# A change to a kernel

A Trainium2 kernel in Tile. Each change is traced through the code before it is run; then its result is given, and at the end why.

## The inputs

The reference program's inputs, by name, type and shape:

~~~text
L0_attn_x: float32 [4, 512, 512]
L0_attn_Wq: float32 [512, 512]
L0_attn_bq: float32 [512]
L0_attn_Wk: float32 [512, 512]
L0_attn_bk: float32 [512]
L0_attn_Wv: float32 [512, 512]
L0_attn_bv: float32 [512]
L0_attn_Wo: float32 [512, 512]
L0_attn_bo: float32 [512]
L0_ffn_gate_cp: float32 [8134]
L0_ffn_up_cp: float32 [8134]
L0_ffn_down_cp: float32 [8134]
~~~

## The kernel

This version passes the check below.

~~~python
import math
from collections import deque
from contextlib import ExitStack
import numpy as np
import concourse.bass as bass
import concourse.tile as tile
from concourse import mybir
from concourse.masks import make_identity
from concourse._compat import with_exitstack
F32 = mybir.dt.float32
I32 = mybir.dt.int32
AF = mybir.ActivationFunctionType
ALU = mybir.AluOpType
PSUM = bass.MemoryType.PSUM
P = 128
B, S, D, H = 4, 512, 512, 16
HD = D // H
INTER = 2048
EPS = 1e-5
NB = D // P
NTT = B * NB
NG = 4
NHG = H // NG
NEG = -3.0e38
LAG = 3
BIG = 3.4e38
SLOPES = [2.0 ** (-8.0 / H * (h + 1)) for h in range(H)]
NSAMP = INTER * D
NCTRL = max(16, int(NSAMP / 128.9))
GRID = np.linspace(0.0, NCTRL - 1.0, NSAMP, dtype=np.float64)
SEG = np.clip(np.floor(GRID).astype(np.int64), 0, NCTRL - 2)
NCG = 8
NCD = 20
NRT = INTER // P
Q32 = 32
ND = 64
NI = 4
NW, NW4 = 11, 4
NST = NW4 + 1
LINKS = [(0, 0), (2, 1), (1, 0), (2, 2), (1, 1), (3, 2), (4, 3), (3, 3)]
def control_parts(rows, cols, nc):
    seg = SEG.reshape(rows, cols)
    f = GRID.reshape(rows, cols) - seg
    f2, f3 = f * f, f * f * f
    h = (
        0.5 * (-f + 2.0 * f2 - f3),
        0.5 * (2.0 - 5.0 * f2 + 3.0 * f3),
        0.5 * (f + 4.0 * f2 - 3.0 * f3),
        0.5 * (f3 - f2),
    )
    rel = seg - seg[:, :1]
    assert rel.min() >= 0 and rel.max() + 4 <= nc
    phi = np.zeros((rows, nc, cols))
    rr, cc = np.meshgrid(np.arange(rows), np.arange(cols), indexing="ij")
    for k in range(4):
        phi[rr, rel + k, cc] = h[k]
    points = np.clip(seg[:, :1] - 1 + np.arange(nc)[None, :], 0, NCTRL - 1)
    return phi, rel, points
def first_knots(rows, cols):
    start = GRID.reshape(rows, cols)[:, 0]
    return (np.floor(start) + 1.0 - start) / (GRID[1] - GRID[0])
def pieces(rel, knot, rows):
    late = (np.ptp(knot[rows]) > 64.0) & (knot[rows] < 64.0)
    return rel[rows] - late[:, None]
def mixed(piece):
    return np.nonzero(piece.max(axis=0) != piece.min(axis=0))[0]
def cubics(samples):
    s = np.asarray(samples, np.float64)
    half = max(0.5 * np.ptp(s), 1.0)
    v = np.vander((s - s.mean()) / half, min(4, len(s)), increasing=True)
    return np.linalg.qr(v)[0]
def runs(samples):
    s = np.sort(np.asarray(samples, np.int64))
    return np.split(s, np.nonzero(np.diff(s) != 1)[0] + 1) if len(s) else []
def matched(options, room):
    owner = {}
    def place(i, seen):
        for slot in ((r, k) for r in options[i] for k in range(room[r])):
            if slot not in seen:
                seen.add(slot)
                if slot not in owner or place(owner[slot], seen):
                    owner[slot] = i
                    return True
        return False
    for i in range(len(options)):
        place(i, set())
    got = np.full(len(options), -1)
    for (r, _), i in owner.items():
        got[i] = r
    return got
def down_groups(rel):
    knot = first_knots(D, INTER)
    order = np.argsort(knot, kind="stable")
    for shift in range(D):
        groups = np.roll(order, -shift).reshape(NB, P)
        quarter = np.full(INTER, -1)
        for r in range(NB):
            m = mixed(pieces(rel, knot, groups[r]))
            if (quarter[m] >= 0).any():
                break
            quarter[m] = r
        room = [INTER // NB - int((quarter == r).sum()) for r in range(NB)]
        free = np.nonzero(quarter < 0)[0]
        if len(free) != sum(room) or min(room) < 0:
            continue
        beside = [set(quarter[max(s - 1, 0) : s + 2].tolist()) - {-1} for s in free]
        got = matched([sorted(o) for o in beside], room)
        alone = free[got < 0]
        lack = [r for r in range(NB) if (got == r).sum() < room[r]]
        if len(alone) == NI and len(lack) == 1:
            quarter[free] = np.where(got < 0, lack[0], got)
            parts = [runs(np.setdiff1d(np.nonzero(quarter == r)[0], alone)) for r in range(NB)]
            if all(4 * len(p) <= ND for p in parts):
                return groups, quarter, alone
    raise AssertionError("no such groups")
def row_order(quarter):
    knot = first_knots(INTER, D)
    order = np.zeros((NRT, NB, Q32), np.int64)
    for r in range(NB):
        i = np.nonzero(quarter == r)[0]
        order[:, r] = i[np.argsort(knot[i], kind="stable")].reshape(NRT, Q32)
    return np.sort(order, axis=2).reshape(NRT, P)
def window(g, w):
    return min(max(8 * g + 129 * w - 1, 0), D - NW)
def row_tables(order):
    phi, rel, points = control_parts(INTER, D, NCG)
    knot = first_knots(INTER, D)
    piece = [pieces(rel, knot, order[g]) for g in range(NRT)]
    coef = np.zeros((NRT, P, NCG, 2 * Q32))
    stretch = np.zeros((P, len(LINKS), NRT * 4))
    for g in range(NRT):
        mix = mixed(piece[g])
        mine = phi[order[g]]
        at = {}
        for w in range(NW4):
            for e in range(NW):
                at[window(g, w) + e] = w // 2 * Q32 + w % 2 * NW + e
        assert all(s in at for s in mix)
        for s in mix:
            coef[g, :, :, at[s]] = mine[:, :, s]
        for r in runs(np.setdiff1d(np.arange(D), mix)):
            assert not np.diff(piece[g][0, r]).any()
            n = sum(window(g, w) + NW // 2 < r[0] for w in range(NW4))
            basis = cubics(r)
            whole = np.zeros((D, 4))
            whole[r, : basis.shape[1]] = basis
            for k in range(basis.shape[1]):
                part, row = divmod(k * NST + n, 2 * NST)
                coef[g, :, :, part * Q32 + 2 * NW + row] = mine[:, :, r] @ basis[:, k]
            for x, (s, q) in enumerate(LINKS):
                if s == n:
                    stretch[:, x, 4 * g : 4 * g + 4] = whole[q * P : (q + 1) * P]
                    whole[q * P : (q + 1) * P] = 0.0
            assert not whole.any()
    return coef, stretch, points[order]
def down_tables(groups, quarter, alone, order):
    phi, rel, points = control_parts(D, INTER, NCD)
    knot = first_knots(D, INTER)
    tile_of = np.zeros(INTER, np.int64)
    row_of = np.zeros(INTER, np.int64)
    for g in range(NRT):
        tile_of[order[g]] = g
        row_of[order[g]] = np.arange(P)
    basis = np.zeros((P, NRT, ND))
    moments = np.zeros((D, NCD, NB, ND))
    single_parts = np.zeros((D, NI, NCD))
    for r in range(NB):
        o = 0
        for run in runs(np.setdiff1d(np.nonzero(quarter == r)[0], alone)):
            c = cubics(run)
            for other in range(NB):
                if other != r:
                    g = groups[other]
                    assert not np.diff(pieces(rel, knot, g)[:, run], axis=1).any()
                    moments[g, :, r, o : o + c.shape[1]] = phi[g][:, :, run] @ c
            basis[row_of[run], tile_of[run], o : o + c.shape[1]] = c
            o += c.shape[1]
        assert o <= ND
    for r in range(NB):
        if r != quarter[alone[0]]:
            single_parts[groups[r]] = phi[groups[r]][:, :, alone].transpose(0, 2, 1)
    parts, ranges = [], []
    for c in range(NCD):
        values = np.stack(
            [
                phi[groups[r], c][:, order[:, r * Q32 : (r + 1) * Q32].reshape(-1)]
                for r in range(NB)
            ]
        ).reshape(NB, P, NRT, Q32)
        mom = moments[groups.reshape(-1), c].reshape(NB, P, NB, ND)
        both = []
        for a in (values, mom):
            hit = np.nonzero(a.any(axis=(0, 1, 2)))[0]
            lo, hi = int(hit[0]), int(hit[-1]) + 1
            both.append((lo, hi))
            parts.append(a[:, :, :, lo:hi].reshape(NB, P, -1))
        ranges.append(both)
    singles = single_parts[groups].transpose(1, 0, 2, 3)
    at = [(int(tile_of[s]), int(row_of[s])) for s in alone]
    return basis, np.concatenate(parts, axis=2), ranges, points[groups], singles, at
def query_scales():
    s = np.zeros((P, NHG), np.float32)
    for h in range(H):
        s[(h % NG) * HD : (h % NG + 1) * HD, h // NG] = 1.0 / math.sqrt(HD) / SLOPES[h]
    return s
def single(a):
    return np.ascontiguousarray(a.astype(np.float32))
GROUPS, _quarter, _alone = down_groups(control_parts(D, INTER, NCD)[1])
APART = int(_quarter[_alone[0]])
HORDER = GROUPS.reshape(-1)
ORDER = row_order(_quarter)
_coef, _stretch, ROW_POINTS = row_tables(ORDER)
_basis, _down, DOWN_RANGES, DOWN_POINTS, _singles, ALONE = down_tables(
    GROUPS, _quarter, _alone, ORDER
)
COEF = single(_coef.transpose(2, 1, 0, 3))
STRETCH, BASIS, DOWN = single(_stretch), single(_basis), single(_down)
SINGLES = single(_singles)
QSCALE = query_scales()
def moment_rows(k, r):
    if k == 0:
        pair = 2 - r // 2 * 2
        return [(pair, 0), (pair + 1, ND)]
    if r == APART:
        return [(r ^ 1, (r ^ 1) % 2 * ND)]
    return [(r ^ 1, 0), (-1, ND)]
def in_order(tc):
    last = {}
    for ins in list(tc.nc.cur_bb.bb.instructions):
        if ins.engine == mybir.EngineType.SP:
            continue
        if ins.engine in last:
            tc.add_manual_dep(
                ins,
                last[ins.engine],
                mybir.DependencyInfo(mybir.DependencyClass.NoSync, mybir.DependencyReason.DATA),
                reason="in order",
            )
        last[ins.engine] = ins.name
@with_exitstack
def block_kernel(
    ctx: ExitStack,
    tc: tile.TileContext,
    xT: bass.AP,
    cols: bass.AP,
    Wo: bass.AP,
    xp: bass.AP,
    Wqp: bass.AP,
    Wkp: bass.AP,
    Wvp: bass.AP,
    rowpts: bass.AP,
    downpts: bass.AP,
    coef: bass.AP,
    stretch: bass.AP,
    basis: bass.AP,
    singles: bass.AP,
    downtab: bass.AP,
    out: bass.AP,
):
    nc = tc.nc
    xpf = xp.rearrange("b s d -> (b s) d")
    keep = ctx.enter_context(tc.tile_pool(name="keep", bufs=1))
    dram = ctx.enter_context(tc.tile_pool(name="dram", bufs=1, space=bass.MemoryType.DRAM))
    mid = [dram.tile([P, S], F32, name=f"mid{j}") for j in range(NTT)]
    xnT = {}
    samples = [dram.tile([D + Q32, S], F32, name=f"samples{b}") for b in range(B)]
    moments = [dram.tile([NRT * 4 * NST, S], F32, name=f"moments{b}") for b in range(B)]
    feat = {0: keep.tile([P, 2, NB, S], F32, name="feat")}
    wT = keep.tile([P, NB, 4, P], F32, name="wT")
    dR = keep.tile([P, NRT, P], F32, name="dR")
    dM = keep.tile([P, 2, NB, P], F32, name="dM")
    basist = keep.tile([P, NRT, ND], F32, name="basist")
    gpt = keep.tile([P, 2, NRT, NCG], F32, name="gpt")
    dpt = keep.tile([P, NB, NCD], F32, name="dpt")
    stretcht = keep.tile([P, len(LINKS), NRT * 4], F32, name="stretcht")
    ident = keep.tile([P, P], F32, name="ident")
    make_identity(nc, ident)
    wp = ctx.enter_context(tc.tile_pool(name="woset", bufs=1))
    xpp = ctx.enter_context(tc.tile_pool(name="xp", bufs=1))
    ctp = ctx.enter_context(tc.tile_pool(name="ctxT", bufs=1))
    xtp = ctx.enter_context(tc.tile_pool(name="xt", bufs=3))
    wsb = {}
    def load_w(name, w, pool):
        wsb[name] = pool.tile([P, NB, D], F32, name=f"w{name}")
        nc.sync.dma_start(out=wsb[name], in_=w.rearrange("(c p) d -> p c d", p=P))
    bcol = wp.tile([P, 5, NHG], F32, name="bcol")
    bocol, qs = bcol[:, 3], bcol[:, 4]
    bqs = wp.tile([P, NHG], F32, name="bqs")
    dist = wp.tile([P, S], F32, name="dist")
    NC = NRT * Q32 + NB * ND
    wd = wp.tile([P, NB, NC], F32, name="wd")
    ctxT = {}
    def proj(b, r, pool, tag):
        xt = []
        def load():
            xt.append(xtp.tile([P, S], F32, name="xt"))
            nc.sync.dma_start(out=xt[0], in_=xT[b, r * P : (r + 1) * P, :])
        def go():
            ps = pool.tile([P, S], F32, name=tag)
            for c in range(NB):
                nc.tensor.matmul(
                    ps,
                    lhsT=wsb["o"][:, c, r * P : (r + 1) * P],
                    rhs=ctxT[b][:, c, :],
                    start=(c == 0),
                    stop=(c == NB - 1),
                )
            nc.vector.scalar_tensor_tensor(
                xt[0], ps, bocol[:, r : r + 1], xt[0], ALU.add, ALU.add
            )
            nc.sync.dma_start(out=mid[b * NB + r], in_=xt[0])
        return [load, go]
    def keep_samples(b):
        nc.sync.dma_start(out=samples[b][:D].rearrange("(c p) s -> p c s", p=P), in_=xnT[b])
    def stretch_moments(b):
        banks = [ps_m.tile([P, S], F32, name="mm") for _ in range(3)]
        place = {0: (0, 0), 2: (0, 1), 1: (1, 0), 3: (1, 1), 4: (2, 0)}
        seen = set()
        for x, (s, q) in enumerate(LINKS):
            k, half = place[s]
            nc.tensor.matmul(
                banks[k][half * 64 : (half + 1) * 64, :],
                lhsT=stretcht[:, x, :],
                rhs=xnT[b][:, q, :],
                start=(s not in seen),
                stop=(s in seen or s in (0, NST - 1)),
            )
            seen.add(s)
        rows = moments[b].rearrange("(m s) d -> s m d", s=NST)
        for k, ps in enumerate(banks):
            n = 64 if k == 2 else P
            o = xtp.tile([P, S], F32, name="out", bufs=2)
            if k == 1:
                nc.scalar.copy(o[:n], ps[:n])
            else:
                nc.vector.tensor_copy(o[:n], ps[:n])
            for s, (at, half) in place.items():
                if at == k:
                    nc.sync.dma_start(out=rows[s], in_=o[half * 64 : (half + 1) * 64])
    def load_feat(b):
        for j in range(NB):
            for w in range(NW4):
                to = feat[b][j * Q32 + w % 2 * NW : j * Q32 + (w % 2 + 1) * NW, w // 2]
                at = [window(NB * q + j, w) for q in range(NB)]
                lo, hi = 0, NB
                if at[1] - at[0] != Q32:
                    lo = 1
                if at[3] - at[2] != Q32:
                    hi = NB - 1
                for q in [*range(lo), *range(hi, NB)]:
                    nc.sync.dma_start(out=to[:, q], in_=samples[b][at[q] : at[q] + NW])
                rows = samples[b][at[lo] : at[lo] + (hi - lo) * Q32]
                nc.sync.dma_start(
                    out=to[:, lo:hi], in_=rows.rearrange("(q r) d -> r q d", r=Q32)[:NW]
                )
            rows = moments[b].rearrange("(q r) d -> r q d", q=NB)
            for part in range(2):
                nc.sync.dma_start(
                    out=feat[b][j * Q32 + 2 * NW : (j + 1) * Q32, part],
                    in_=rows[(2 * j + part) * 2 * NST : (2 * j + part + 1) * 2 * NST],
                )
    with ExitStack() as att:
        spl = att.enter_context(tc.tile_pool(name="spl", bufs=2))
        attw = att.enter_context(tc.tile_pool(name="attw", bufs=1))
        qkp = att.enter_context(tc.tile_pool(name="qk", bufs=2))
        vp = att.enter_context(tc.tile_pool(name="v", bufs=2))
        sp = att.enter_context(tc.tile_pool(name="soft", bufs=1))
        tp = att.enter_context(tc.tile_pool(name="turn", bufs=1))
        stat = att.enter_context(tc.tile_pool(name="stat", bufs=4))
        ps_s = att.enter_context(tc.tile_pool(name="ps_s", bufs=NG, space=PSUM))
        ps_c = att.enter_context(tc.tile_pool(name="ps_c", bufs=1, space=PSUM))
        ps_m = att.enter_context(tc.tile_pool(name="ps_m", bufs=3, space=PSUM))
        xpt = {}
        def load_x(b):
            xpt[b] = xpp.tile([P, NB, D], F32, name="xp")
            for t in range(NB):
                r = (b * NB + t) * P
                nc.sync.dma_start(out=xpt[b][:, t], in_=xpf[r : r + P, :])
        singlet = attw.tile([P, NB, NI, NCD], F32, name="singlet")
        wsingle = attw.tile([P, NB, NI], F32, name="wsingle")
        load_x(0)
        load_w("v", Wvp, attw)
        nc.sync.dma_start(out=bcol, in_=cols)
        load_w("q", Wqp, attw)
        load_w("k", Wkp, attw)
        nc.sync.dma_start(out=gpt, in_=rowpts)
        nc.sync.dma_start(out=dpt, in_=downpts)
        nc.sync.dma_start(out=stretcht, in_=stretch)
        nc.sync.dma_start(out=basist, in_=basis)
        nc.sync.dma_start(out=singlet, in_=singles)
        nc.gpsimd.iota(
            dist,
            pattern=[[1, S]],
            base=1 - S,
            channel_multiplier=0,
            allow_small_or_imprecise_dtypes=True,
        )
        nc.gpsimd.affine_select(
            out=dist[:, S - P :],
            in_=dist[:, S - P :],
            pattern=[[-1, P]],
            compare_op=ALU.is_ge,
            fill=NEG,
            base=0,
            channel_multiplier=1,
        )
        def row_weight_steps():
            w2 = dR.rearrange("p (w a) (t x) -> p w (a t) x", w=2, x=2 * Q32)
            room = wd.rearrange("p r n -> p (r n)")
            size = NRT * 2 * Q32
            spare = [
                feat[0].rearrange("p h c s -> p (h c s)")[:, k * size : (k + 1) * size]
                for k in range(3)
            ]
            temps = [room[:, :size], room[:, size : 2 * size]]
            shaped = lambda a: a.rearrange("p (t x) -> p t x", x=2 * Q32)
            tabs = {}
            def load(c):
                def go():
                    tabs[c] = shaped(spare[c % 3])
                    nc.sync.dma_start(out=tabs[c], in_=coef[c])
                return go
            def term(c, w):
                tmp = w2[:, w] if c == 0 else shaped(temps[w])
                def times():
                    g = gpt[:, w, :, c : c + 1].to_broadcast([P, NRT, 2 * Q32])
                    nc.vector.tensor_tensor(tmp, tabs[c], g, ALU.mult)
                def plus():
                    nc.vector.tensor_tensor(w2[:, w], w2[:, w], tmp, ALU.add)
                return [times, plus] if c else [times]
            def turn_rows(q):
                def go():
                    ps = ps_m.tile([P, 4, P], F32, name="mm")
                    for w in range(2):
                        for part in range(2):
                            for k in range(NB):
                                nc.tensor.matmul(
                                    ps[k * Q32 : (k + 1) * Q32, 2 * w + part, :],
                                    lhsT=w2[:, w, NB * q + k, part * Q32 : (part + 1) * Q32],
                                    rhs=ident,
                                    start=True,
                                    stop=True,
                                )
                    nc.scalar.copy(wT[:, q], ps)
                return go
            steps = [(0.0, load(0)), (0.0, load(1))]
            for c in range(NCG):
                if c + 2 < NCG:
                    steps.append((0.0, load(c + 2)))
                for w in range(2):
                    steps += [(1.2, half) for half in term(c, w)]
            return steps, [(1.0, turn_rows(q)) for q in range(NB)]
        sizes = [(NRT * (y[1] - y[0]), NB * (m[1] - m[0])) for y, m in DOWN_RANGES]
        offsets = np.cumsum([0] + [v + m for v, m in sizes])
        PER = 2
        widest = int(max(offsets[c + PER] - offsets[c] for c in range(0, NCD, PER)))
        def down_steps():
            tabs = {}
            def clear():
                nc.gpsimd.memset(wd, 0.0)
            def load(r, c):
                def go():
                    lo, hi = int(offsets[c]), int(offsets[c + PER])
                    tabs[r, c] = spl.tile([P, widest], F32, name="tab")
                    nc.sync.dma_start(out=tabs[r, c][:, : hi - lo], in_=downtab[r, :, lo:hi])
                return go
            def term(r, c):
                def go():
                    tab = tabs[r, c - c % PER]
                    at = int(offsets[c] - offsets[c - c % PER])
                    for part, n in enumerate(sizes[c]):
                        lo, hi = DOWN_RANGES[c][part]
                        cut = slice(0, NRT * Q32) if part == 0 else slice(NRT * Q32, NC)
                        groups = NRT if part == 0 else NB
                        w = wd[:, r, cut].rearrange("p (t x) -> p t x", t=groups)[:, :, lo:hi]
                        nc.vector.scalar_tensor_tensor(
                            w,
                            tab[:, at : at + n].rearrange("p (t x) -> p t x", t=groups),
                            dpt[:, r, c : c + 1],
                            w,
                            ALU.mult,
                            ALU.add,
                        )
                        at += n
                return go
            def turn_values(q):
                def go():
                    ps = ps_m.tile([P, NB, P], F32, name="mm")
                    for k in range(NB):
                        g = NB * q + k
                        for r in range(NB):
                            nc.tensor.matmul(
                                ps[r * Q32 : (r + 1) * Q32, k, :],
                                lhsT=wd[:, r, g * Q32 : (g + 1) * Q32],
                                rhs=ident,
                                start=True,
                                stop=True,
                            )
                    nc.scalar.copy(dR[:, NB * q : NB * (q + 1)], ps)
                return go
            def single_terms():
                cp = dpt.rearrange("p r (o c) -> p r o c", o=1).to_broadcast([P, NB, NI, NCD])
                nc.vector.tensor_tensor(singlet, singlet, cp, ALU.mult)
                nc.vector.tensor_reduce(
                    wsingle, singlet, axis=mybir.AxisListType.X, op=ALU.add
                )
            def turn_moments(k):
                def go():
                    ps = ps_m.tile([P, NB, P], F32, name="mm")
                    for r in range(NB):
                        m = wd[:, r, NRT * Q32 :].rearrange("p (t x) -> p t x", x=ND)
                        for src, lo in moment_rows(k, r):
                            w = wsingle[:, r, :] if src < 0 else m[:, src, :]
                            nc.tensor.matmul(
                                ps[lo : lo + w.shape[1], r, :],
                                lhsT=w,
                                rhs=ident,
                                start=True,
                                stop=True,
                            )
                    for r in range(NB):
                        for src, lo in moment_rows(k, r):
                            rows = slice(lo, lo + (NI if src < 0 else ND))
                            nc.scalar.copy(dM[rows, k, r], ps[rows, r])
                return go
            loads = [(r, c) for r in range(NB) for c in range(0, NCD, PER)]
            steps = [(0.0, clear), (0.0, load(*loads[0])), (0.0, load(*loads[1]))]
            for n, (r, c0) in enumerate(loads):
                steps += [(0.7, term(r, c)) for c in range(c0, c0 + PER)]
                if n + 2 < len(loads):
                    steps.append((0.0, load(*loads[n + 2])))
            steps.append((0.8, single_terms))
            steps += [(1.0, turn_values(q)) for q in range(NB)]
            return steps + [(1.0, turn_moments(k)) for k in range(2)]
        mean = wp.tile([P, NTT, 2], F32, name="mean")
        rstd = wp.tile([P, NTT], F32, name="rstd")
        variance, ready = {}, {}
        def stat_steps(b):
            r = rstd[:, b * NB : (b + 1) * NB]
            def moments_of(t):
                st = stat.tile([P, 6], F32, name="st")
                nc.vector.bn_stats(st, xpt[b][:, t])
                nc.vector.bn_aggr(mean[:, b * NB + t], st)
            def guess():
                variance[b] = var = stat.tile([P, NB], F32, name="var")
                nc.vector.tensor_scalar_add(var, mean[:, b * NB : (b + 1) * NB, 1], EPS)
                nc.vector.tensor_scalar(
                    r.bitcast(I32), var.bitcast(I32), -0.5, float(0x5F3759DF), ALU.mult, ALU.add
                )
            def better():
                nw = stat.tile([P, NB], F32, name="nw")
                nc.vector.tensor_tensor(nw, r, r, ALU.mult)
                nc.vector.tensor_tensor(nw, nw, variance[b], ALU.mult)
                nc.vector.tensor_scalar(nw, nw, -0.5, 1.5, ALU.mult, ALU.add)
                nc.vector.tensor_tensor(r, r, nw, ALU.mult)
            return [lambda t=t: moments_of(t) for t in range(NB)] + [guess] + 4 * [better]
        def first_stats(t0):
            r = rstd[:, t0 : t0 + 2]
            def moments_of(t):
                st = stat.tile([P, 6], F32, name="st")
                nc.vector.bn_stats(st, xpt[0][:, t])
                nc.vector.bn_aggr(mean[:, t], st)
            def root():
                variance[t0] = var = stat.tile([P, NB], F32, name="var")[:, :2]
                nc.vector.tensor_scalar_add(var, mean[:, t0 : t0 + 2, 1], EPS)
                nc.scalar.activation(r, var, AF.Sqrt)
            def better():
                inv = stat.tile([P, NB], F32, name="inv")[:, :2]
                nc.vector.reciprocal(inv, r)
                nw = stat.tile([P, NB], F32, name="nw")[:, :2]
                nc.vector.tensor_tensor(nw, inv, inv, ALU.mult)
                nc.vector.tensor_tensor(nw, nw, variance[t0], ALU.mult)
                nc.vector.tensor_scalar(nw, nw, -0.5, 1.5, ALU.mult, ALU.add)
                nc.vector.tensor_tensor(r, inv, nw, ALU.mult)
            return lambda: moments_of(t0), lambda: moments_of(t0 + 1), root, better
        def norm(b, t):
            def go():
                j = b * NB + t
                xn = tp.tile([P, D], F32, name="xn", bufs=2)
                ready[b, t] = xn
                nc.vector.tensor_scalar(
                    xn,
                    xpt[b][:, t],
                    mean[:, j, 0:1],
                    rstd[:, j : j + 1],
                    ALU.subtract,
                    ALU.mult,
                )
            def turn_it():
                xn = ready.pop((b, t))
                if t == 0:
                    xnT[b] = xtp.tile([P, NB, S], F32, name="xnT", bufs=2)
                ps = ps_m.tile([P, NB, P], F32, name="mm")
                for cb in range(NB):
                    nc.tensor.transpose(ps[:, cb, :], xn[:, cb * P : (cb + 1) * P], ident)
                nc.scalar.copy(xnT[b][:, :, t * P : (t + 1) * P], ps)
            return go, turn_it
        qk, vals = {}, {}
        def project(name, b, hg):
            def go():
                ps = ps_m.tile([P, S], F32, name="mm")
                for c in range(NB):
                    nc.tensor.matmul(
                        ps,
                        lhsT=wsb[name][:, c, hg * P : (hg + 1) * P],
                        rhs=xnT[b][:, c, :],
                        start=(c == 0),
                        stop=(c == NB - 1),
                    )
                o = qkp.tile([P, S], F32, name=f"{name}T")
                g = slice(hg, hg + 1)
                if name == "q":
                    nc.scalar.activation(o, ps, AF.Identity, bias=bqs[:, g], scale=qs[:, g])
                else:
                    nc.scalar.activation(o, ps, AF.Identity, bias=bcol[:, 1, g])
                qk[b, hg, name] = o
            return go
        def value(b, t):
            def go():
                if t == 0:
                    vals[b] = vp.tile([P, NB, D], F32, name="v")
                ps = ps_m.tile([P, D], F32, name="mm")
                for c in range(NB):
                    nc.tensor.matmul(
                        ps,
                        lhsT=xnT[b][:, c, t * P : (t + 1) * P],
                        rhs=wsb["v"][:, c, :],
                        start=(c == 0),
                        stop=(c == NB - 1),
                    )
                nc.vector.tensor_copy(vals[b][:, t, :], ps)
            return go
        units = [(b, hg, i) for b in range(B) for hg in range(NHG) for i in range(NB)]
        soft, pT, banks = {}, {}, {}
        def scores(u):
            b, hg, i = u
            nk = (i + 1) * P
            if i != 1:
                banks[b, hg] = [ps_s.tile([P, S], F32, name="s") for _ in range(NG)]
                for k, at in ((0, 0), (1, P)) if i == 0 else ((i, 0),):
                    for j in range(NG):
                        rows = slice(j * HD, (j + 1) * HD)
                        nc.tensor.matmul(
                            banks[b, hg][j][:, at : at + (k + 1) * P],
                            lhsT=qk[b, hg, "q"][rows, k * P : (k + 1) * P],
                            rhs=qk[b, hg, "k"][rows, : (k + 1) * P],
                            start=True,
                            stop=True,
                        )
            at = P if i == 1 else 0
            ps = [bank[:, at : at + nk] for bank in banks[b, hg]]
            p = sp.tile([P, NG, nk], F32, name=f"p{i}")
            low = stat.tile([P, NG], F32, name="low")
            total = stat.tile([P, NG], F32, name="sum")
            for j in range(NG):
                nc.vector.tensor_tensor_reduce(
                    out=p[:, j, :nk],
                    in0=ps[j],
                    in1=dist[:, S - nk :],
                    scale=-SLOPES[hg * NG + j],
                    scalar=BIG,
                    op0=ALU.add,
                    op1=ALU.min,
                    accum_out=low[:, j : j + 1],
                )
            soft[u] = p, low, total
        def exponentials(u, heads):
            p, low, total = soft[u]
            nk = (u[2] + 1) * P
            for j in heads:
                nc.scalar.activation(
                    p[:, j, :nk],
                    p[:, j, :nk],
                    AF.Exp,
                    bias=low[:, j : j + 1],
                    scale=-1.0,
                    accum_out=total[:, j : j + 1],
                )
        def normalize(u):
            p, _, total = soft[u]
            nk = (u[2] + 1) * P
            inv = stat.tile([P, NG], F32, name="inv")
            nc.vector.reciprocal(inv, total)
            for j in range(NG):
                nc.gpsimd.tensor_scalar(
                    p[:, j, :nk], p[:, j, :nk], inv[:, j : j + 1], 1.0, ALU.mult, ALU.mult
                )
        def turn(u, c):
            b, hg, i = u
            if i == c:
                pT[b, hg, c] = tp.tile([P, NG, (NB - c) * P], F32, name=f"pT{c}")
            p = soft[u][0]
            ps = ps_m.tile([P, NG, P], F32, name="mm")
            for j in range(NG):
                nc.tensor.transpose(ps[:, j, :], p[:, j, c * P : (c + 1) * P], ident)
            out = pT[b, hg, c][:, :, (i - c) * P : (i - c + 1) * P]
            if c % 2:
                nc.vector.tensor_copy(out, ps)
            else:
                nc.scalar.copy(out, ps)
        def values(b, hg):
            ps = ps_c.tile([P, S], F32, name="c")
            for c in range(NB):
                w = pT.pop((b, hg, c))
                for j in range(NG):
                    nc.tensor.matmul(
                        ps[j * HD : (j + 1) * HD, c * P :],
                        lhsT=vals[b][:, c, hg * P + j * HD : hg * P + (j + 1) * HD],
                        rhs=w[:, j, :],
                        start=(c == 0),
                        stop=(c == NB - 1),
                    )
            if hg == 0:
                if b == B - 1:
                    room = wd.rearrange("p r n -> p (r n)")[:, : NB * S]
                    ctxT[b] = room.rearrange("p (c s) -> p c s", c=NB)
                else:
                    ctxT[b] = ctp.tile([P, NB, S], F32, name="ctxT")
            def keep_it():
                nc.scalar.activation(
                    ctxT[b][:, hg], ps, AF.Identity, bias=bcol[:, 2, hg : hg + 1]
                )
            return keep_it
        items = {n: [] for n in range(len(units) + LAG)}
        small = {n: [] for n in range(len(units) + LAG)}
        early = {n: [] for n in range(len(units) + LAG)}
        def project_out(b, spots):
            for r, n in enumerate(spots):
                load, go = proj(b, r, ps_m, "mm")
                items[n - 2].append(load)
                (early if n % NB == NB - 1 else items)[n].append(go)
        for b in range(B):
            at = 4 * NHG * b
            for hg in range(NHG):
                nb, nh = divmod(b * NHG + hg + 1, NHG)
                if nb < B:
                    items[at + 4 * hg - (b > 0 and hg == 1)].append(project("q", nb, nh))
                    items[at + 4 * hg + 1].append(project("k", nb, nh))
            if b == 0:
                items[0].pop()
                items[0], items[1] = items[1], []
                for n, t in ((1, 1), (2, 2), (3, 3)):
                    items[n].append(value(0, t))
            elif b < B - 1:
                project_out(b - 1, [at + n for n in (4, 5, 6, 7)])
            else:
                project_out(b - 1, [at + n for n in (4, 6, 13, 14)])
            if b + 1 < B:
                for t in range(NB):
                    go, turn_it = norm(b + 1, t)
                    small[at + 7 + t].append(go)
                    items[at + 8 + t].append(turn_it)
                for n, t in ((10, 0), (11, 1), (14, 2), (15, 3)):
                    items[at + n].append(value(b + 1, t))
                for n, step in zip((1, 2, 3, 4, 5, 5, 6, 6, 7), stat_steps(b + 1)):
                    small[at + n].append(step)
                if b + 2 < B:
                    items[at + 11].append(lambda b=b: load_x(b + 2))
        for b in range(B):
            at = 4 * NHG * b
            items[max(at - 4, 0)].append(lambda b=b: keep_samples(b))
            items[[9, 18, 34, 50][b]].append(lambda b=b: stretch_moments(b))
        items[52].append(lambda: load_feat(0))
        (row_terms, row_turns), down = row_weight_steps(), down_steps()
        weights = deque(row_terms + down[:3] + row_turns + down[3:])
        warm = ps_m.tile([P, NB, P], F32, name="mm")
        for k in range(16):
            nc.tensor.matmul(warm[:, k % NB, :], lhsT=ident, rhs=ident, start=True, stop=True)
        one, two = first_stats(0), first_stats(2)
        for step in (*one[:3], two[0], one[3]):
            step()
        norms = [norm(0, t) for t in range(NB)]
        norms[0][0]()
        norms[1][0]()
        norms[0][1]()
        for step in two[1:]:
            step()
        norms[1][1]()
        norms[2][0]()
        norms[3][0]()
        value(0, 0)()
        nc.vector.tensor_tensor(bqs, bcol[:, 0], qs, ALU.mult)
        norms[2][1]()
        norms[3][1]()
        project("q", 0, 0)()
        project("k", 0, 0)()
        project("q", 0, 1)()
        load_x(1)
        load_w("o", Wo, wp)
        def some_weights(us):
            while weights and us > 0.0:
                cost, step = weights.popleft()
                step()
                us -= cost
        for n in range(len(units) + LAG):
            u = units[n] if n < len(units) else None
            old = units[n - LAG] if n >= LAG else None
            if 0 <= n - 1 < len(units):
                normalize(units[n - 1])
            if u:
                scores(u)
            for step in early[n]:
                step()
            keep_it = None
            if n % NB == NB - 1 and n >= NB + LAG:
                g = n // NB - 1
                keep_it = values(g // NHG, g % NHG)
                exponentials(u, range(NG - 1))
                keep_it()
                exponentials(u, range(NG - 1, NG))
            turns = list(range(old[2] + 1)) if old else []
            for c in turns[:1]:
                turn(old, c)
            if u and not keep_it:
                exponentials(u, range(2))
            for c in turns[1:2]:
                turn(old, c)
            if u and not keep_it:
                exponentials(u, range(2, NG))
            budget = 0.0 if n < NB else (2.4, 2.4, 1.2, 2.4)[n % NB] - 0.6 * len(small[n])
            some_weights(0.5 * budget)
            for step in items[n]:
                step()
            for c in turns[2:]:
                turn(old, c)
            for step in small[n]:
                step()
            some_weights(0.5 * budget)
            if old:
                soft.pop(old)
        assert not weights
        values(B - 1, NHG - 1)()
    featp = ctx.enter_context(tc.tile_pool(name="feat", bufs=1))
    dzp = ctx.enter_context(tc.tile_pool(name="dz", bufs=1))
    dxp = ctx.enter_context(tc.tile_pool(name="dx", bufs=2))
    midp = ctx.enter_context(tc.tile_pool(name="midp", bufs=NB))
    actp = ctx.enter_context(tc.tile_pool(name="actp", bufs=NB + 1))
    intp = ctx.enter_context(tc.tile_pool(name="intp", bufs=6 * NB))
    ps_g = ctx.enter_context(tc.tile_pool(name="ps_g", bufs=NB, space=PSUM))
    ps_o = ctx.enter_context(tc.tile_pool(name="ps_o", bufs=NB, space=PSUM))
    def product(b, q, w):
        ps = [ps_g.tile([P, S], F32, name="g") for _ in range(NB)]
        for part in range(2):
            for k in range(NB):
                rows = slice(k * Q32, (k + 1) * Q32)
                nc.tensor.matmul(
                    ps[k],
                    lhsT=wT[rows, q, 2 * w + part, :],
                    rhs=feat[b][rows, part, q, :],
                    start=(part == 0),
                    stop=(part == 1),
                )
        return ps
    acts, inner, own, sums, res, dz, beside = {}, {}, {}, {}, {}, {}, {}
    spot = [r for r in range(NB) if r != APART].index
    def gate(b, q):
        for k, ps in enumerate(product(b, q, 0)):
            acts[k] = actp.tile([P, S], F32, name="act")
            nc.scalar.activation(acts[k], ps, AF.Silu)
    def up(b, q):
        for k, ps in enumerate(product(b, q, 1)):
            o = intp.tile([P, S], F32, name="inner")
            nc.vector.tensor_tensor(o, ps, acts.pop(k), ALU.mult)
            inner[b, NB * q + k] = o
            for j, (g, p) in enumerate(ALONE):
                if g == NB * q + k:
                    nc.sync.dma_start(
                        out=apart(b)[ND + j : ND + j + 1],
                        in_=o[p : p + 1].rearrange("p (o s) -> p o s", o=1).to_broadcast(
                            [1, NB - 1, S]
                        ),
                    )
    def apart(b):
        if b not in beside:
            beside[b] = dxp.tile([ND + NI, NB - 1, S], F32, name="dx")
        return beside[b]
    def inner_moments(b, tiles):
        for g in tiles[::2]:
            if g == 0:
                own[b] = [ps_o.tile([P, S], F32, name="o") for _ in range(NB)]
            for r in range(NB):
                for half in range(2):
                    rows = slice(r * Q32, (r + 1) * Q32)
                    nc.tensor.matmul(
                        own[b][r][half * ND : (half + 1) * ND, :],
                        lhsT=basist[rows, g + half, :],
                        rhs=inner[b, g + half][rows, :],
                        start=(g == 0),
                        stop=(g == NRT - 2),
                    )
        if tiles[-1] == NRT - 1:
            ps = own.pop(b)
            dz[b] = [dzp.tile([P, S], F32, name=f"dz{k}") for k in range(2)]
            dx = apart(b)
            halves = [dz[b][r // 2][r % 2 * ND : (r % 2 + 1) * ND] for r in range(NB)]
            for half, bank in zip(halves, ps):
                nc.scalar.copy(half, bank[ND:])
            for half, bank in zip(halves, ps):
                nc.vector.tensor_tensor(half, bank[:ND], half, ALU.add)
            for r, half in enumerate(halves):
                if r ^ 1 != APART:
                    nc.scalar.copy(dx[:ND, spot(r ^ 1)], half)
    def down_values(b, tiles, pool, tag):
        for g in tiles:
            if g == 0:
                sums[b] = [pool.tile([P, S], F32, name=tag) for _ in range(NB)]
                for r in range(NB):
                    res[b, r] = midp.tile([P, S], F32, name="res")
                    nc.sync.dma_start(out=res[b, r], in_=mid[b * NB + r])
            o = inner.pop((b, g))
            for r in range(NB):
                rows = slice(r * Q32, (r + 1) * Q32)
                nc.tensor.matmul(
                    sums[b][r],
                    lhsT=dR[rows, g, :],
                    rhs=o[rows, :],
                    start=(g == 0),
                    stop=False,
                )
    def down_moments(b):
        dx = beside.pop(b)
        for r in range(NB):
            nc.tensor.matmul(
                sums[b][r], lhsT=dM[:, 0, r], rhs=dz[b][1 - r // 2], start=False, stop=False
            )
            if r == APART:
                rows = slice((r ^ 1) % 2 * ND, ((r ^ 1) % 2 + 1) * ND)
                rhs = dz[b][r // 2][rows]
            else:
                rows = slice(0, ND + NI)
                rhs = dx[:, spot(r)]
            nc.tensor.matmul(sums[b][r], lhsT=dM[rows, 1, r], rhs=rhs, start=False, stop=True)
            o = res.pop((b, r))
            nc.vector.tensor_tensor(o, sums[b][r], o, ALU.add)
            nc.sync.dma_start(out=out[b, r * P : (r + 1) * P, :], in_=o)
    last = [proj(B - 1, r, ps_o, "o") for r in range(NB)]
    for load, _ in last[:3]:
        load()
    first_plan = (
        "F G0 P0 U0 P1 G1 P2 U1 P3 G2 M0:4 U2 M4:6 G3 M6:8 U3"
    )
    plan = (
        "F G0 m8:12 U0 m12:16 G1 R0:4 U1 R4:8 G2 R8:13 U2 R13:16 S G3 M0:6 U3 M6:8"
    )
    last_plan = (
        "G0 m8:12 U0 m12:16 G1 R0:4 U1 R4:8 G2 R8:13 U2 R13:16 S G3 M0:6 U3"
    )
    end_plan = "m6:16 E S"
    def carry_out(b, steps):
        for step in steps.split():
            kind, which = step[0], step[1:]
            tiles = range(*map(int, which.split(":"))) if ":" in which else None
            if kind == "G":
                gate(b, int(which))
            elif kind == "U":
                up(b, int(which))
            elif kind == "P":
                last[int(which)][1]()
                if int(which) == 0:
                    last[3][0]()
            elif kind == "M":
                inner_moments(b, tiles)
            elif kind == "m":
                inner_moments(b - 1, tiles)
            elif kind == "F":
                feat[b + 1] = (keep if b % 2 else featp).tile([P, 2, NB, S], F32, name="feat")
                load_feat(b + 1)
            elif kind == "R":
                down_values(b - 1, tiles, ps_o, "o")
            elif kind == "E":
                down_values(b - 1, range(NRT), ps_g, "g")
            else:
                down_moments(b - 1)
    for b in range(B):
        carry_out(b, first_plan if b == 0 else plan if b + 1 < B else last_plan)
    carry_out(B, end_plan)
def kernel(**inputs):
    import concourse.bacc as _bacc
    from concourse.bass_utils import run_bass_kernel_spmd as _run
    given = {}
    x = np.asarray(inputs["L0_attn_x"])
    given["xp"] = x
    given["xT"] = np.ascontiguousarray(x[:, :, HORDER].transpose(0, 2, 1))
    given["Wo"] = np.ascontiguousarray(np.asarray(inputs["L0_attn_Wo"])[:, HORDER])
    by_columns = lambda a: np.asarray(a).reshape(NHG, P).T
    biases = [by_columns(inputs[f"L0_attn_b{k}"]) for k in "qkv"]
    biases.append(by_columns(np.asarray(inputs["L0_attn_bo"])[HORDER]))
    given["cols"] = np.ascontiguousarray(np.stack(biases + [QSCALE], axis=1).astype(np.float32))
    for k in "qkv":
        given[f"W{k}p"] = np.asarray(inputs[f"L0_attn_W{k}"])
    gate, up, down = (np.asarray(inputs[f"L0_ffn_{k}_cp"]) for k in ("gate", "up", "down"))
    rows = np.stack([gate[ROW_POINTS], up[ROW_POINTS]])
    given["rowpts"] = np.ascontiguousarray(rows.transpose(2, 0, 1, 3))
    given["downpts"] = np.ascontiguousarray(down[DOWN_POINTS].transpose(1, 0, 2))
    given["coef"], given["stretch"], given["basis"] = COEF, STRETCH, BASIS
    given["singles"] = SINGLES
    given["downtab"] = DOWN
    nc = _bacc.Bacc("TRN2", target_bir_lowering=False, num_devices=1)
    arrays, args = {}, []
    for name in (
        "xT cols Wo xp Wqp Wkp Wvp rowpts downpts coef stretch basis singles downtab"
    ).split():
        a = given[name]
        arrays[f"in_{name}_dram"] = a
        args.append(
            nc.dram_tensor(
                f"in_{name}_dram", a.shape, mybir.dt.from_np(a.dtype), kind="ExternalInput"
            ).ap()
        )
    args.append(nc.dram_tensor("out_dram", (B, D, S), F32, kind="ExternalOutput").ap())
    with tile.TileContext(nc) as tc:
        block_kernel(tc, *args)
        in_order(tc)
    done = np.asarray(_run(nc, [arrays], core_ids=[0]).results[0]["out_dram"])
    return np.ascontiguousarray(done[:, np.argsort(HORDER), :].transpose(0, 2, 1))
~~~

## The check

Each version is built for the chip and then run in the instruction-level simulator with its race detector on. The run must end, and the outputs must be finite and agree with the reference within bounds. A version can fail by a data race, a semaphore race, a deadlock, NaN or inf, wrong values, a read of memory that it has not written, or a refusal by the build. The simulator fills memory that was never written with NaN and refuses most reads of bytes that still belong to an earlier tile. Tile gives a tile its slot at its first write; tiles of one tag take their slots in the order in which the code first writes them, while other ready work may be reordered; a deadlock over slots is found when the kernel is built. The race detector takes semaphore waits and drains, with what follows from them, as order. Queue order serves between TensorE's matmuls and transposes, except in the row-tile case below; on another engine it does not order a compute instruction's write after an earlier compute instruction's read, whatever the distance. It also counts as data races, when nothing orders them, two engines on one PSUM bank and 32-partition quadrant, reads included; two matmuls from different row tiles of one tiling mode into one bank and quadrant; and two Pool instructions in which different Q7 cores both read or both write the same 16 partitions, the cores being counted from each operand's start partition. A wait on an engine's compute instruction covers its earlier compute instructions. Most reads of SBUF or PSUM bytes last written under another tensor's name are refused, padding included.

## Change 1, to the kernel above

~~~diff
--- before.py
+++ after.py
@@ -759,7 +759,7 @@
         for b in range(B):
             at = 4 * NHG * b
             items[max(at - 4, 0)].append(lambda b=b: keep_samples(b))
-            items[[9, 18, 34, 50][b]].append(lambda b=b: stretch_moments(b))
+            items[(20, 18, 34, 60)[b]].append(lambda b=b: stretch_moments(b))
         items[52].append(lambda: load_feat(0))
         (row_terms, row_turns), down = row_weight_steps(), down_steps()
         weights = deque(row_terms + down[:3] + row_turns + down[3:])
@@ -838,8 +838,8 @@
     intp = ctx.enter_context(tc.tile_pool(name="intp", bufs=6 * NB))
     ps_g = ctx.enter_context(tc.tile_pool(name="ps_g", bufs=NB, space=PSUM))
     ps_o = ctx.enter_context(tc.tile_pool(name="ps_o", bufs=NB, space=PSUM))
-    def product(b, q, w):
-        ps = [ps_g.tile([P, S], F32, name="g") for _ in range(NB)]
+    def product(b, q, w, pool, tag):
+        ps = [pool.tile([P, S], F32, name=tag) for _ in range(NB)]
         for part in range(2):
             for k in range(NB):
                 rows = slice(k * Q32, (k + 1) * Q32)
@@ -854,11 +854,11 @@
     acts, inner, own, sums, res, dz, beside = {}, {}, {}, {}, {}, {}, {}
     spot = [r for r in range(NB) if r != APART].index
     def gate(b, q):
-        for k, ps in enumerate(product(b, q, 0)):
+        for k, ps in enumerate(product(b, q, 0, ps_g, "g")):
             acts[k] = actp.tile([P, S], F32, name="act")
             nc.scalar.activation(acts[k], ps, AF.Silu)
-    def up(b, q):
-        for k, ps in enumerate(product(b, q, 1)):
+    def up(b, q, pool=ps_g, tag="g"):
+        for k, ps in enumerate(product(b, q, 1, pool, tag)):
             o = intp.tile([P, S], F32, name="inner")
             nc.vector.tensor_tensor(o, ps, acts.pop(k), ALU.mult)
             inner[b, NB * q + k] = o
@@ -907,7 +907,7 @@
                 for r in range(NB):
                     res[b, r] = midp.tile([P, S], F32, name="res")
                     nc.sync.dma_start(out=res[b, r], in_=mid[b * NB + r])
-            o = inner.pop((b, g))
+            o = inner[b, g]
             for r in range(NB):
                 rows = slice(r * Q32, (r + 1) * Q32)
                 nc.tensor.matmul(
@@ -936,16 +936,13 @@
     last = [proj(B - 1, r, ps_o, "o") for r in range(NB)]
     for load, _ in last[:3]:
         load()
-    first_plan = (
-        "F G0 P0 U0 P1 G1 P2 U1 P3 G2 M0:4 U2 M4:6 G3 M6:8 U3"
-    )
-    plan = (
-        "F G0 m8:12 U0 m12:16 G1 R0:4 U1 R4:8 G2 R8:13 U2 R13:16 S G3 M0:6 U3 M6:8"
-    )
-    last_plan = (
-        "G0 m8:12 U0 m12:16 G1 R0:4 U1 R4:8 G2 R8:13 U2 R13:16 S G3 M0:6 U3"
-    )
-    end_plan = "m6:16 E S"
+    plans = [
+        "F G0 P0 U0 P1 G1 P2 U1 P3 G2 V2 G3 V3",
+        "F G0 m0:8 U0 m8:16 G1 R0:6 U1 R6:12 G2 R12:16 U2 S G3 V3",
+        "F G0 m0:8 U0 m8:16 G1 R0:6 U1 R6:12 G2 R12:16 U2 S G3 V3",
+        "G0 m0:8 U0 m8:16 G1 R0:6 U1 R6:12 G2 R12:16 U2 S G3 V3",
+        "E0:12 m0:16 E12:16 S",
+    ]
     def carry_out(b, steps):
         for step in steps.split():
             kind, which = step[0], step[1:]
@@ -954,6 +951,8 @@
                 gate(b, int(which))
             elif kind == "U":
                 up(b, int(which))
+            elif kind == "V":
+                up(b, int(which), ps_o, "o")
             elif kind == "P":
                 last[int(which)][1]()
                 if int(which) == 0:
@@ -968,12 +967,11 @@
             elif kind == "R":
                 down_values(b - 1, tiles, ps_o, "o")
             elif kind == "E":
-                down_values(b - 1, range(NRT), ps_g, "g")
+                down_values(b - 1, tiles, ps_g, "g")
             else:
                 down_moments(b - 1)
-    for b in range(B):
-        carry_out(b, first_plan if b == 0 else plan if b + 1 < B else last_plan)
-    carry_out(B, end_plan)
+    for b, steps in enumerate(plans):
+        carry_out(b, steps)
 def kernel(**inputs):
     import concourse.bacc as _bacc
     from concourse.bass_utils import run_bass_kernel_spmd as _run
~~~

### Trace

**Step 1. The diff, hunk by hunk.**
- Hunk 1: `stretch_moments(b)` runs at n = 20, 18, 34, 60 in place of 9, 18, 34, 50. It touches `xnT` (2 slots), PSUM tag "mm" (3 banks), tag "out" (2 slots) and DRAM `moments[b]`.
- Hunk 2: `product` takes a pool and a tag.
- Hunk 3: `gate` passes `ps_g`; `up` defaults to `ps_g` but may be given `ps_o`.
- Hunk 4: `inner.pop((b, g))` becomes `inner[b, g]`.
- Hunk 5: five new plans in a list, with V steps and with `m` and `E` reordered.
- Hunk 6: kind "V" calls `up(..., ps_o, "o")`.
- Hunk 7: "E" takes a tile range, and the driver enumerates `plans`.

**Step 2. Does the later `stretch_moments(0)` still read `xnT[0]`?** `xnT[b]` comes from `xtp.tile(..., name="xnT", bufs=2)`. `NHG` is 4, so each batch spans 16 units. `items[at + 8 + t].append(turn_it)` puts `xnT[1]` at n = 8..11, `xnT[2]` at 24..27 and `xnT[3]` at 40..43. The third tile takes the slot of `xnT[0]`, at n = 24. The read at n = 20 precedes that in code, so the slot goes over only after these matmuls. `xnT[3]` takes the slot of `xnT[1]` at 40, well after 18. At n = 60 `xnT[3]` is complete, and no fifth tile exists. The move stays inside the lifetimes.

**Step 3. Are the moments written before they are loaded?** `items[52].append(lambda: load_feat(0))` reads `moments[0]`, written at 20. `load_feat(1)` comes in plan 0, after unit 66, and reads `moments[1]` from 18. `load_feat(3)` comes in plan 2 and needs `moments[3]`, from n = 60. The `items` dictionary has keys 0..66, so 60 is executed. Each DRAM tile is written before it is read, under its own name.

**Step 4. Can three "mm" banks at n = 20 or 60 lock up?** `stretch_moments` first writes bank 0 (s = 0), then bank 1 (s = 1), then bank 2 (s = 4), and only then evacuates. Three slots exist, and every earlier "mm" tile has its evacuating copy traced before this step: projection in `go`, turns by their copies, weight turns by `nc.scalar.copy`. At n = 20 the preceding item is `proj(0, 0)`, whose `scalar_tensor_tensor` reads its bank inside the same step. At n = 60 the other item added by `project_out` is the load of an `xt` for n = 62, with no PSUM. `in_order` keeps each engine other than SP in code order, so all waits point backwards. The three "out" tiles in two slots wait on the first one's DMAs. No cycle.

**Step 5. Plan 0 and the two PSUM pools.** `ps_g` and `ps_o` have 4 banks each. P0..P3 take the four "o" slots, and each is read by vector into `xt`. V2 takes four more "o" tiles: `product` writes `ps[k]` for k = 0..3 in order, each waiting on that vector read. V3 waits on V2's `tensor_tensor(o, ps, acts.pop(k), ALU.mult)`. G2 and G3 use "g", freed by U1 and by G2's Silu. Each V follows its own G, so `acts` holds keys 0..3; `act` has 5 slots, and no second gate comes before an `up`.

**Step 6. Does V put two row tiles into one bank?** In `product`, `ps[k]` receives only rows k·32..k·32+31, for part 0 and part 1, so one row tile per bank. The bank's former user may be another row tile or a full-array matmul (P, or `down_moments`). Between them lies the vector read, which waited on those matmuls, and V's first matmul waits on that read. The order therefore rests on semaphores and not on the queue. `start=(part == 0)` with M = 128 clears all four quadrants of the bank, as the Trainium skill's PSUM page describes zero regions; no other group is open there. Vector may read PSUM, and one operand only is in PSUM.

**Step 7. Plan 1, by hand.** G0 uses "g". `m0:8` calls `inner_moments(0, range(8))`: g = 0, 2, 4, 6, with `own[0]` allocated at g = 0 on "o" after V3's evacuation. U0 uses "g". `m8:16` gives g = 8..14 with stop at 14 = NRT − 2; `tiles[-1]` is 15, so `dz[0]` and `dx` are made and the "o" banks read. R0:6 allocates `sums[0]` on "o" after those reads. R6:12 and R12:16 finish 16 tiles. S adds the moments with stop=True and vector reads the four banks. V3 takes them afterwards. Every tile index 0..15 appears once in `m` and once in R. Plans 2 and 3 repeat this.

**Step 8. Does keeping `inner` entries hold slots?** A tile's release depends on its accessors, not on the dictionary; `xnT` already keeps all four entries over two slots. Numbering the inner tiles 16b + g, tile n needs tile n − 24 released. U0 and U1 of plan 1 are 16..23: free. U2 is 24..27 and needs `inner[0, 0..3]`, whose `m` and R readers are earlier. V3 is 28..31 and needs 4..7, also done. In plan 2, U0 (32..35) needs 8..11 and U1 (36..39) needs 12..15, finished in plan 1. U2 (40..43) needs `inner[1, 0..3]`, read by `m0:8` and R0:6 of plan 2. No wait points forward.

**Step 9. The end plan.** "E0:12" at b = 4 reads `inner[3, 0..11]` on `ps_g`; the last "g" users are G3's Silus. `m0:16` then reads all of `inner[3, g]`, which a pop would have removed, so hunk 4 is needed here. `own[3]` sits on "o", freed by V3. E12:16 continues `sums[3]` with start only at g = 0, so the split does not restart the accumulation. S follows, with `dz[3]` and `dx` written in `m0:16`.

**Step 10. Are the single-slot `dz` tiles and the rest safe?** `dz[b]` is rewritten in the next plan's `m8:16`, after S of the previous batch has read it. `dx` has two slots; `dx[2]` first appears in plan 2, after S(0). Its rows 64..67 come by DMA inside `up`, also on the V path, since the loop over `ALONE` is shared. `res` has four slots, reloaded at R0 or E0 after the earlier S. `feat[2]` refills the `keep` slot in plan 1 after plan 0's V3 matmuls. Kind "M" is simply unused.

**Step 11. Weighing.** No fault was found. The riskiest new access is V3 writing "o" banks straight after `down_moments`, across different row tiles; `nc.vector.tensor_tensor(o, sums[b][r], o, ALU.add)` closes it, since V3 must wait for that read. The accumulations keep their terms and only change place. The forecast is a pass.

Verdict before the run: it passes the check (chance of passing: 93 in 100).

### Result

The version passed the check. It also gave the right result on a Trainium2 chip.

## Why change 1 passed

A near version deadlocked:

~~~text
DeadlockException: Deadlock detected!
Tile feat_4628 (needed by I-4629, InstDMACopy from kernel.py::351) is waiting for a slot of tag 'feat' (without tag= or offset=, a tile's tag is its name) of pool 'keep' (bufs=1); all of that tag's slots are held by feat_84.
Tile feat_4993 (needed by I-4994, InstDMACopy from kernel.py::351) is waiting for a slot of tag 'feat' (without tag= or offset=, a tile's tag is its name) of pool 'feat' (bufs=1); all of that tag's slots are held by feat_4370.
[cut]
~~~

From that version to this one (the hunks that bear on the fault; 5 others are left out):

~~~diff
--- before.py
+++ after.py
@@ -937,14 +937,11 @@
     for load, _ in last[:3]:
         load()
-    first_plan = (
-        "F G0 P0 U0 P1 G1 P2 U1 G2 M0:4 U2 P3 M4:6 G3 M6:8 U3"
-    )
-    plan = (
-        "F G0 m8:12 U0 m12:16 G1 R0:4 U1 R4:8 G2 R8:13 U2 R13:16 S G3 M0:6 U3 M6:8"
-    )
-    last_plan = (
-        "G0 m8:12 U0 m12:16 G1 R0:4 U1 R4:8 G2 R8:13 U2 R13:16 S G3 M0:6 U3"
-    )
-    end_plan = "m6:16 E S"
+    plans = [
+        "F G0 P0 U0 P1 G1 P2 U1 P3 G2 V2 G3 V3",
+        "F G0 m0:8 U0 m8:16 G1 R0:6 U1 R6:12 G2 R12:16 U2 S G3 V3",
+        "F G0 m0:8 U0 m8:16 G1 R0:6 U1 R6:12 G2 R12:16 U2 S G3 V3",
+        "G0 m0:8 U0 m8:16 G1 R0:6 U1 R6:12 G2 R12:16 U2 S G3 V3",
+        "E0:12 m0:16 E12:16 S",
+    ]
     def carry_out(b, steps):
         for step in steps.split():
~~~

The resource that decides is the four "o" banks of `ps_o`. Here P0 to P3 take them and are read into `xt`. V2 and V3 follow, each evacuated by vector. Only plan 1's `m0:8` opens `own[0]`, and `m8:16` evacuates all four before `R0:6` opens `sums[0]`. Every group of four closes before the next opens, so each slot wait points to an earlier instruction.

The near version's order was `G2 M0:4 U2 P3 M4:6`. M0:4 gives all four banks to `own[0]`, which is released only after plan 1's `m12:16`. P3 then needs another "o" bank, while `in_order` places the matmuls of M4:6 and everything later on TensorE behind P3. That is a cycle. `P3 G2 V2`, with no M in plan 0, removes it; in the passing kernel `P3 G2 M0:4` did.

The printed part of the message names only `feat_4628`, behind `feat_84`, and `feat_4993`, behind `feat_4370`. These are likely consequences: G3 and U3, which still read `feat[0]`, stand behind P3. The "o" pair is not in the printed part.

The deciding rule comes from the code: a tile held open over a later request for its slot deadlocks when engine order puts its release behind that request.

The trace in hindsight. Steps 5 and 7 decided it: P0 to P3 fill "o" first, and `own[0]` opens only after V3 and closes before R. On these points they hold on a recount. Step 7 is wrong in one detail, that `m8:16` makes `dx`: `up` already makes it in plan 0, through `apart(b)` in the loop over `ALONE`, and `m8:16` only fills its first 64 rows.

Step 3's "after unit 66" should be loop step n = 66, since there are 64 units; the order it states is right.

Step 4 is false in three places. "the preceding item is `proj(0, 0)`": the item just before is the xt load for n = 22; the projection stands one earlier, so the outcome is unchanged. "`in_order` keeps each engine other than SP in code order, so all waits point backwards": fixed order does not give that, since the near version also calls `in_order` and deadlocked. "every earlier "mm" tile has its evacuating copy": `warm` is only written, by 16 matmuls, and has no copy, so its slot comes free after those matmuls. The other "mm" tiles are freed by the copies traced earlier.

The pass settles the slot doubts of steps 2, 8 and 10 for the build. The chip run gave the right result.

To carry over. When a plan string moves steps that share a PSUM tag, list the tag's tiles in first-write order and check that an accumulator holding every slot is evacuated before the next step that asks for one. With engine order pinned, a request placed inside that span deadlocks when that order puts the accumulator's release behind the request.
